# A change to a kernel

A Trainium2 kernel in raw Bass. Each change is traced through the code before it is run; then its result is given, and at the end why.

## The inputs

From the reference program:

~~~python
kernel_name = 'mk_seq_postln_d1_jaxref_r8_51399b'
_drawn_inputs = setup_inputs
def setup_inputs(seed: int=0):
    np.random.seed(seed)
    _w = jnp.asarray
    def _L0_attn_setup():
        import jax, jax.numpy as jnp
        import numpy as np
        import math
        B, S, D_IN, D_KQ, D_OUT = (4, 256, 128, 128, 128)
        key = jax.random.key(seed)
        ks = jax.random.split(key, 7)
        sc = 0.02
        return {'x': jax.random.normal(ks[0], (B, S, D_IN), jnp.float32), 'Wq': jax.random.normal(ks[1], (D_KQ, D_IN), jnp.float32) * sc, 'bq': jax.random.normal(ks[2], (D_KQ,), jnp.float32) * sc, 'Wk': jax.random.normal(ks[3], (D_KQ, D_IN), jnp.float32) * sc, 'bk': jax.random.normal(ks[4], (D_KQ,), jnp.float32) * sc, 'Wv': jax.random.normal(ks[5], (D_OUT, D_IN), jnp.float32) * sc, 'bv': jax.random.normal(ks[6], (D_OUT,), jnp.float32) * sc}
    _L0_attn_in = _L0_attn_setup()
    def _L0_ffn_setup():
        import jax, jax.numpy as jnp
        import numpy as np
        DIM = 128
        INTER = 128
        N_EXPERTS = 8
        TOPK = 2
        N_SHARED = 2
        key = jax.random.key(seed)
        ks = jax.random.split(key, 10)
        s = 0.02
        return {'x': jax.random.normal(ks[0], (4, 256, DIM), dtype=jnp.float32), 'gate_w': jax.random.normal(ks[1], (N_EXPERTS, DIM), dtype=jnp.float32) * s, 'gate_bias': jax.random.normal(ks[2], (N_EXPERTS,), dtype=jnp.float32) * s, 'w1': jax.random.normal(ks[3], (N_EXPERTS, INTER, DIM), dtype=jnp.float32) * s, 'w3': jax.random.normal(ks[4], (N_EXPERTS, INTER, DIM), dtype=jnp.float32) * s, 'w2': jax.random.normal(ks[5], (N_EXPERTS, DIM, INTER), dtype=jnp.float32) * s, 'sw1': jax.random.normal(ks[6], (N_SHARED * INTER, DIM), dtype=jnp.float32) * s, 'sw3': jax.random.normal(ks[7], (N_SHARED * INTER, DIM), dtype=jnp.float32) * s, 'sw2': jax.random.normal(ks[8], (DIM, N_SHARED * INTER), dtype=jnp.float32) * s}
    _L0_ffn_in = _L0_ffn_setup()
    _d = {'L0_attn_x': _L0_attn_in['x'], 'L0_attn_Wq': _L0_attn_in['Wq'], 'L0_attn_bq': _L0_attn_in['bq'], 'L0_attn_Wk': _L0_attn_in['Wk'], 'L0_attn_bk': _L0_attn_in['bk'], 'L0_attn_Wv': _L0_attn_in['Wv'], 'L0_attn_bv': _L0_attn_in['bv'], 'L0_ffn_gate_w': _L0_ffn_in['gate_w'], 'L0_ffn_gate_bias': _L0_ffn_in['gate_bias'], 'L0_ffn_w1': _L0_ffn_in['w1'], 'L0_ffn_w3': _L0_ffn_in['w3'], 'L0_ffn_w2': _L0_ffn_in['w2'], 'L0_ffn_sw1': _L0_ffn_in['sw1'], 'L0_ffn_sw3': _L0_ffn_in['sw3'], 'L0_ffn_sw2': _L0_ffn_in['sw2']}
    _x0 = _d['L0_attn_x']
    _d['L0_attn_x'] = jax.random.normal(jax.random.fold_in(jax.random.key(seed), 1), (2, 1024, 128), dtype=_x0.dtype)
    del _x0
    return _d
def setup_inputs(seed=0):
    import zlib
    import numpy as np
    out = dict(_drawn_inputs(seed))
    spreads = {}
    factors = {'L0_attn_Wq': 8.0,
     'L0_attn_bq': 8.0,
     'L0_attn_Wk': 8.0,
     'L0_attn_bk': 8.0,
     'L0_attn_Wv': 2.923,
     'L0_ffn_gate_w': 8.0,
     'L0_ffn_gate_bias': 8.0,
     'L0_ffn_w1': 8.0,
     'L0_ffn_w3': 8.0,
     'L0_ffn_w2': 8.0,
     'L0_ffn_sw1': 6.944,
     'L0_ffn_sw3': 6.895,
     'L0_ffn_sw2': 6.903}
    for name, (base, spread) in spreads.items():
        noise = np.random.default_rng([zlib.crc32(name.encode()), seed]).standard_normal(out[name].shape)
        drawn = base * np.exp(spread * noise) if base else spread * noise
        out[name] = jnp.asarray(drawn.astype(out[name].dtype))
    for name, factor in factors.items():
        out[name] = (out[name] * factor).astype(out[name].dtype)
    return out
~~~

## The kernel

This version passes the check below. Parts that the changes do not touch are left out, as marked.

~~~python
import concourse.bass as bass
from concourse import mybir
from contextlib import ExitStack
def attention_moe_block(nc, x, xT_in, w_att, cols_in, rows_in, w1T_in, w3T_in, w2T_in, out):
    f32, f32r, bf16 = mybir.dt.float32, mybir.dt.float32r, mybir.dt.bfloat16
    u32, i32 = mybir.dt.uint32, mybir.dt.int32
    ALU, ACT, AX = mybir.AluOpType, mybir.ActivationFunctionType, mybir.AxisListType
    B, S, D = x.shape
    P = 128
    C = 512
    CT = C // P
    ST = S // P
    NT = B * ST
    NCH = B * S // C
    E = cols_in.shape[1] - 2
    NE = w1T_in.shape[1] // P
    SH = NE - E
    TOPK = 2
    SCALE = float(D) ** -0.5
    EPS = 1e-5
    MASKED = -1e30
    WARM = 9
    assert D == P and S == 2 * C and B == 2 and SH == 2
    MORE = (TOPK * S - 1) // P
    TILES = E + MORE
    FG = E // CT
# ... lines 27 to 34 stand in the diff
    G0 = [sum(len(g) for g in GROUPS[:i]) for i in range(ST + 1)]
    GPS = G0[ST]
    BY_ACT = [0, 1, 1, 1, 0, 1, 1, 1, 0, 1, 0, 1]
    def by_act(n):
        return n >= GPS or BY_ACT[n] == 1
    def groups_of(act, upto):
        return sum(by_act(n) == act for n in range(upto))
    def group_of(g, k):
        return GPS * (g // ST) + G0[g % ST] + k
# ... lines 44 to 54 stand in the diff
        b, k = divmod(n, RG)
# ... lines 56 to 68 stand in the diff
        def sb(name, shape, dt=f32):
            return ctx.enter_context(nc.sbuf_tensor(name, shape, dt))
        def sem(name):
            return ctx.enter_context(nc.semaphore(name))
        ident = sb("ident", [P, P])
        ident16 = sb("ident16", [P, P], bf16)
# ... lines 75 to 89 left out
        ws = [sb(f"ws{n}", [P, SH * P]) for n in "132"]
        we = sb("we", [P, E, 3 * P])
        xs = sb("xs", [P, NT, D])
        xT = sb("xT", [P, B * S])
        kT = sb("kT", [P, B, S])
        qT = sb("qT", [P, B, S])
        v = sb("v", [P, NT, D])
        negmax = sb("negmax", [P, NT])
        rowsum = sb("rowsum", [P, NT])
        rinv = sb("rinv", [P, NT])
# ... lines 100 to 102 left out
        x1 = sb("x1", [P, NT, D])
        x1T = sb("x1T", [P, NCH, C])
        stats = sb("stats", [P, NT, 6])
        mv1 = sb("mv1", [P, NT, 2])
        mv2 = sb("mv2", [P, NT, 2])
        ve1 = sb("ve1", [P, NT])
        ve2 = sb("ve2", [P, NT])
        rstd1 = sb("rstd1", [P, NT])
        rstd2 = sb("rstd2", [P, NT])
        lmax = sb("lmax", [P, CT])
        cent = sb("cent", [P, NCH, CT, E])
        expo = sb("expo", [P, NCH, CT, E])
# ... lines 115 to 120 left out
        chosen = sb("chosen", [P, NCH, TOPK, CT, E])
        any16 = sb("any16", [P, NCH, CT, E], bf16)
        picked = sb("picked", [P, TOPK, CT, E])
        gates = sb("gates", [P, NCH, TOPK, CT])
        slot_no = sb("slot_no", [P, NCH, CT, E])
        slots = sb("slots", [P, NCH, TOPK, CT], i32)
        rows_y = sb("rows_y", [P, NCH, TOPK, CT], i32)
        count = sb("count", [P, B, E], i32)
# ... lines 129 to 136 left out
        table = sb("table", [P, B, 2, MORE], i32)
        skip = sb("skip", [P, B, E])
# ... lines 139 to 141 left out
        row_picked = sb("row_picked", [P, TOPK, CT, E])
        x_in = sb("x_in", [P, RING, CT, D])
        w_in = sb("w_in", [P, WRING, CT, 3 * P])
# ... lines 145 to 147 left out
        y_out = sb("y_out", [P, YRING, CT, D])
        y_back = sb("y_back", [P, NCH, CT, TOPK, D])
        zeros = y_back[:, :, :, :, :].rearrange("p f t k d -> p (f t k d)")[:, 0:REGION // ZEROS]
# ... lines 151 to 155 left out
        ps_t = ctx.enter_context(nc.psum_tensor("ps_t", [P, 2, C], f32))
        ps_z = ctx.enter_context(nc.psum_tensor("ps_z", [P, C], f32))
        ps_m = ctx.enter_context(nc.psum_tensor("ps_m", [P, C], f32))
        consts_ready, warm_ready = sem("consts_ready"), sem("warm_ready")
        pool_step, dve_step = sem("pool_step"), sem("dve_step")
        ld_xT = [sem(f"ld_xT{k}") for k in range(3)]
# ... lines 162 to 168 stand in the diff
        scores_ready, negmax_ready, probs_ready = sem("scores_ready"), sem("negmax_ready"), sem("probs_ready")
        pT_made, pT_by_act, pT_by_dve = sem("pT_made"), sem("pT_by_act"), sem("pT_by_dve")
        z_made, rinv_ready, y1_ready = sem("z_made"), sem("rinv_ready"), sem("y1_ready")
        stats1_ready, mv1_ready = sem("stats1_ready"), sem("mv1_ready")
        var1_ready, rstd1_ready, x1_ready = sem("var1_ready"), sem("rstd1_ready"), sem("x1_ready")
        expo_ready, any_ready = sem("expo_ready"), sem("any_ready")
        slots_ready, table_ready, rows_y_ready = sem("slots_ready"), sem("table_ready"), sem("rows_y_ready")
        zeros_ready, xs_cleared = sem("zeros_ready"), [sem(f"xs_cleared{b}") for b in range(B)]
        scattered = [sem(f"scattered{b}") for b in range(B)]
        x_loaded = [sem(f"x_loaded{k}") for k in range(RING)]
        w_picked = sem("w_picked")
        xsT_made, xsT_ready = sem("xsT_made"), sem("xsT_ready")
        a_made, b_made, silu_ready, h_ready = sem("a_made"), sem("b_made"), sem("silu_ready"), sem("h_ready")
# ... lines 182 to 188 stand in the diff
        @block.sync
        def _(sp):
            sp.dma_start(xT[:, 0:C], xT_in[:, 0:C]).then_inc(ld_xT[0], 16)
            sp.dma_start(xT[:, C:S], xT_in[:, C:S]).then_inc(ld_xT[1], 16)
            sp.dma_start(xs[:, :, :], x.rearrange("b (t p) d -> p (b t) d", p=P)).then_inc(ld_x, 16)
            sp.dma_start(xT[:, S:2 * S], xT_in[:, S:2 * S]).then_inc(ld_xT[2], 16)
# ... lines 195 to 203 stand in the diff
            sp.wait_ge(zeros_ready, 1)
            for b in range(B):
# ... lines 206 to 217 stand in the diff
                rows_in = xs_dram[n // RG]
                if more_no(n) is None:
                    e0 = CT * (n % RG)
                    sp.dma_start(x_in[:, n % RING, :, :],
# ... lines 222 to 245 stand in the diff
            def link(ins):
                steps[0] += 1
                ins.then_inc(pool_step, 1)
                pool.wait_ge(pool_step, steps[0])
            link(nc.gpsimd.memset(ident[:, :], 0.0))
            nc.gpsimd.affine_select(out=ident[:, :], in_=ident[:, :], compare_op=ALU.not_equal, fill=1.0,
# ... lines 252 to 254 left out
                                    base=0, pattern=[[-1, P]], channel_multiplier=1).then_inc(consts_ready, 1)
            link(nc.gpsimd.memset(mask16[:, :], 0.0))
            nc.gpsimd.affine_select(out=mask16[:, :], in_=mask16[:, :], compare_op=ALU.is_ge, fill=MASKED,
                                    base=0, pattern=[[-1, P]], channel_multiplier=1).then_inc(consts_ready, 1)
            link(nc.gpsimd.memset(minus_half[:, :], -0.5))
            def rstd1_tile(g):
# ... lines 261 to 267 stand in the diff
            def xs_with_bv(f):
                if f == 2:
                    pool.wait_ge(ld_rows, 16)
                    pool.wait_ge(ld_x, 16)
                t0, t1 = CT * f, CT * (f + 1)
                nc.gpsimd.tensor_tensor(xs[:, t0:t1, :], xs[:, t0:t1, :],
                                        bv.unsqueeze(1).to_broadcast([P, CT, D]), ALU.add).then_inc(xs_ready, 1)
            def scatter(f, t):
                pool.wait_ge(slots_ready, f + 1)
                if f % 2 == 0 and t == 0:
                    pool.wait_ge(xs_cleared[f // 2], 16)
                for k in range(TOPK):
                    nc.gpsimd.indirect_dma_start(
                        xs_dram[f // 2], bass.IndirectOffsetOnAxis(slots[:, f, k, t:t + 1], 0),
                        x1[:, CT * f + t, :], None).then_inc(scattered[f // 2], 16)
            def gather(f, t):
                if t == 0:
                    b = f // 2
                    pool.wait_ge(rows_y_ready, f + 1)
                    for k in range(YRING):
                        pool.wait_ge(y_stored[k], 16 * len(range(k, RG * (b + 1), YRING)))
                for k in range(TOPK):
# ... lines 290 to 296 stand in the diff
                                         base=0, pattern=[[-1, P]], channel_multiplier=1))
            nc.gpsimd.memset(ones16[:, :], 1.0)
            nc.gpsimd.iota(expert_no[:, :, :], pattern=[[0, CT], [1, E]], base=0, channel_multiplier=0)
            nc.gpsimd.iota(region_no[:, :], pattern=[[S, E]], base=0, channel_multiplier=0)
            nc.gpsimd.iota(row_base[:, :], pattern=[[P - S, E]], base=0, channel_multiplier=0)
# ... lines 302 to 304 left out
            nc.gpsimd.affine_select(out=upto[:, :, :], in_=upto[:, :, :], compare_op=ALU.is_ge, fill=0.0,
                                    base=0, pattern=[[1, E], [-1, E]], channel_multiplier=0).then_inc(consts_ready, 1)
            for g in range(1, NT):
                rstd1_tile(g)
                if g in (3, 5):
# ... lines 310 to 335 stand in the diff
            act.dma_start(cols[:, :], cols_in).then_inc(ld_cols, 16)
            act.dma_start(rows[:, :], rows_in.partition_broadcast(P)).then_inc(ld_rows, 16)
            def kq_out(b, n, src):
                c, q = n // 2, n % 2
                return nc.scalar.activation((qT if q else kT)[:, b, C * c:C * (c + 1)], src, ACT.Identity,
# ... lines 341 to 355 left out
            def pT_out(g):
                for k, (j0, j1) in enumerate(GROUPS[g % ST]):
# ... lines 358 to 362 left out
            def v_later(b, c):
                act.wait_ge(m_made, M[f"v{b}{c}"] + 1)
                t0 = ST * b + CT * c
                nc.scalar.copy(v[:, t0:t0 + CT, :].rearrange("p t d -> p (t d)"), ps_m[:, :]).then_inc(m_free, 1)
            def x1T_out(f):
                act.wait_ge(m_made, M[f"x1T{f}"] + 1)
                nc.scalar.copy(x1T[:, f], ps_m[:, :]).then_inc(m_free, 1)
# ... lines 370 to 372 left out
            def xsT_out(n):
                w = P * tiles_of(n)
# ... lines 375 to 378 left out
            def silu_step(j):
                w = C if STEPS[j][0] == "s" else P * tiles_of(STEPS[j][1])
# ... lines 381 to 384 left out
            def y_group_out(n):
                act.wait_ge(ffn_made, Z["r", n] + 1)
                if n >= YRING:
                    act.wait_ge(y_stored[n % YRING], 16 * (n // YRING))
                w = tiles_of(n)
                nc.scalar.copy(y_out[:, n % YRING, 0:w, :].rearrange("p t d -> p (t d)"),
                               ps_z[:, 0:P * w]).then_inc(z_free, 1)
            def y_store(n):
                b, k = divmod(n, RG)
                w = tiles_of(n)
                act.wait_ge(z_free, Z["r", n] + 1)
                act.dma_start(ys_dram[b][CT * P * k:CT * P * k + P * w, :].rearrange("(t p) d -> p t d", p=P),
                              y_out[:, n % YRING, 0:w, :]).then_inc(y_stored[n % YRING], 16)
            act.wait_ge(warm_ready, 1)
            nc.scalar.activation(act_dummy[:, 0:1], warm[:, 0:1], ACT.Exp)
            act.wait_ge(ld_cols, 16)
            act.wait_ge(watt_ready, 2)
            kq_first(0, ps_s[:, 0, 0:C])
            kq_first(1, ps_s[:, 0, C:2 * C])
            exp(0)
# ... lines 405 to 411 stand in the diff
                if g + 1 < NT:
                    exp(g + 1)
                if g == 0:
                    kq_first(2, ps_z[:, :])
                if g == 1:
# ... lines 417 to 426 left out
                    v_later(1, 1)
                if g == 15:
                    router_exp(2)
                pT_out(g)
                if g == 5:
# ... lines 432 to 438 stand in the diff
                kind, n, s = STEPS[j]
                if kind == "r" and n + 1 < B * RG and n + 1 != RG:
# ... lines 441 to 457 stand in the diff
            steps = [0]
            def link(ins):
                steps[0] += 1
                ins.then_inc(dve_step, 1)
                dve.wait_ge(dve_step, steps[0])
# ... lines 463 to 466 left out
            def pT_out(g):
                for k, (j0, j1) in enumerate(GROUPS[g % ST]):
# ... lines 469 to 474 left out
            def v_out(b, c, src):
                t0 = ST * b + CT * c
                return nc.vector.tensor_tensor(v[:, t0:t0 + CT, :], src.rearrange("p (t d) -> p t d", d=D),
# ... lines 478 to 507 left out
            def router_centre(f):
                dve.wait_ge(m_made, M[f"logits{f}"] + 1)
                lg = ps_m[:, 0:CT * E].rearrange("p (t e) -> p t e", e=E)
                link(nc.vector.tensor_reduce(lmax[:, :], lg, AX.X, ALU.max))
                nc.vector.tensor_tensor(cent[:, f], lg, lmax[:, :].unsqueeze(2).to_broadcast([P, CT, E]),
                                        ALU.subtract).then_inc(m_free, 1)
            def by_choice(ap):
                return ap.unsqueeze(1).to_broadcast([P, TOPK, CT, E])
            def router_top(f):
# ... lines 517 to 531 left out
                for k in range(TOPK):
# ... lines 533 to 538 left out
            def router_slots(f):
                dve.wait_ge(m_made, M[f"rank{f}"] + 1)
                now = ps_m[:, 0:CT * E].rearrange("p (t e) -> p t e", e=E)
                ins = nc.vector.tensor_tensor(slot_no[:, f], now,
                                              region_no[:, :].unsqueeze(1).to_broadcast([P, CT, E]), ALU.add)
                if f % 2 == 0:
                    ins.then_inc(m_free, 1)
                    dve.wait_ge(m_free, M[f"rank{f}"] + 1)
                else:
                    link(ins)
                link(nc.vector.tensor_tensor(picked[:, :, :, :], chosen[:, f], by_choice(slot_no[:, f]), ALU.mult))
                with nc.allow_low_precision("whole numbers below 2**24"):
                    nc.vector.tensor_reduce(slots[:, f], picked[:, :, :, :], AX.X, ALU.add).then_inc(slots_ready, 1)
            def router_counts(b):
                nc.vector.tensor_scalar(count[:, b, :], ps_m[:, CT * E:CT * E + E], -1.0, 0.0,
                                        ALU.add, ALU.max).then_inc(m_free, 1)
            def tile_table(b):
# ... lines 556 to 566 left out
                nc.vector.tensor_scalar(table[:, b, 1, :], tile_e[:, :], float(E - 1), None, ALU.min)
# ... lines 568 to 571 left out
                nc.vector.tensor_scalar(table[:, b, 0, :], tile_in[:, :], float(E * S), None,
                                        ALU.min).then_inc(table_ready, 1)
            def y_skip(b):
                link(nc.vector.tensor_tensor(skip[:, b, :], tile_end[:, :], n_tiles[:, :], ALU.subtract))
                link(nc.vector.scalar_tensor_tensor(skip[:, b, :], skip[:, b, :], float(P), skip_base[:, :],
                                                    ALU.mult, ALU.add))
            def y_rows(f):
                def by_tile(ap):
                    return ap.unsqueeze(1).to_broadcast([P, CT, E])
                nc.vector.tensor_tensor(row[:, :, :], slot_no[:, f], by_tile(row_base[:, :]), ALU.add)
                link(nc.vector.tensor_tensor(rank[:, :, :], slot_no[:, f], by_tile(region_no[:, :]), ALU.subtract))
                link(nc.vector.scalar_tensor_tensor(skipped[:, :, :], rank[:, :, :], float(P), by_tile(skip[:, f // 2, :]),
                                                    ALU.is_ge, ALU.mult))
                link(nc.vector.tensor_tensor(row[:, :, :], row[:, :, :], skipped[:, :, :], ALU.add))
                link(nc.vector.tensor_tensor(row_picked[:, :, :, :], chosen[:, f], by_choice(row[:, :, :]), ALU.mult))
                with nc.allow_low_precision("whole numbers below 2**24"):
                    nc.vector.tensor_reduce(rows_y[:, f], row_picked[:, :, :, :], AX.X, ALU.add).then_inc(rows_y_ready, 1)
            def h_step(j):
                w = C if STEPS[j][0] == "s" else P * tiles_of(STEPS[j][1])
                dve.wait_ge(silu_ready, j + 1)
                dve.wait_ge(b_made, j + 1)
                if j >= 4:
                    dve.wait_ge(ffn_made, Z[STEPS[j - 4][0:2]] + 1)
                nc.vector.tensor_tensor(h[:, j % 4, 0:w], silu[:, j % 2, 0:w], ps_s[:, j % 2, C:C + w],
                                        ALU.mult).then_inc(h_ready, 1)
            def pick_w(m):
                n = group_no(m)
                b, k = divmod(m, MG)
                if m == 0:
                    dve.wait_ge(ld_we, 48)
# ... lines 602 to 611 stand in the diff
            def shared_sum(f):
                dve.wait_ge(ffn_made, Z["s", f] + 1)
# ... lines 614 to 621 stand in the diff
                        g = CT * f + t
                        last = nc.vector.scalar_tensor_tensor(y2[:, g, :], y_back[:, f, t, k, :],
                                                              gates[:, f, k, t:t + 1], y2[:, g, :], ALU.mult, ALU.add)
                    link(last)
            def norm2_stats(f, t0=0, t1=CT):
                g0, g1 = CT * f + t0, CT * f + t1
                for g in range(g0, g1):
                    last = nc.vector.bn_stats(stats[:, g, :], y2[:, g, :])
                link(last)
                for g in range(g0, g1):
# ... lines 632 to 638 stand in the diff
                                                   ALU.subtract, ALU.mult)
                last.then_inc(o_ready, 1)
            nc.vector.memset(warm[:, :], 0.0).then_inc(warm_ready, 1)
            nc.vector.memset(zeros, 0.0).then_inc(zeros_ready, 1)
            dve.wait_ge(ld_watt, 16)
            nc.vector.tensor_scalar(watt[:, P:2 * P], watt[:, P:2 * P], SCALE, None, ALU.mult).then_inc(watt_ready, 1)
            dve.wait_ge(ld_cols, 16)
            nc.vector.tensor_scalar(bqk[:, 0:1], bqk[:, 0:1], SCALE, None, ALU.mult).then_inc(watt_ready, 1)
            row_max(0)
            dve.wait_ge(ld_rows, 16)
            dve.wait_ge(v_made, 1)
            v_out(0, 0, ps_t[:, 0, :]).then_inc(v_ready, 1)
# ... lines 651 to 659 stand in the diff
                    router_centre(2)
                if g + 1 < NT:
                    row_max(g + 1)
                if g == 6:
                    router_centre(0)
# ... lines 665 to 670 stand in the diff
                    norm1_mean(g - 1)
                    norm1_var(g - 1)
                if g >= 2:
                    norm1_apply(g - 2)
# ... lines 675 to 733 stand in the diff
            def project(b, n, to):
                c, q = n // 2, n % 2
                if n < 4:
                    return mm(to, watt[:, P * q:P * (q + 1)], xT[:, S * b + C * c:S * b + C * (c + 1)],
                              start=True, stop=True)
# ... lines 739 to 748 left out
            def scores(g):
                b, i = divmod(g, ST)
# ... lines 751 to 767 left out
            def transpose_probs(g):
                pe.wait_ge(probs_ready, g + 1)
                for k, (j0, j1) in enumerate(GROUPS[g % ST]):
# ... lines 771 to 780 left out
            def attend(g):
                b, i = divmod(g, ST)
# ... lines 783 to 801 left out
            def transpose_x1(f):
                pe.wait_ge(x1_ready, CT * (f + 1))
                pe.wait_ge(m_free, M[f"x1T{f}"])
                for t in range(CT):
                    last = nc.tensor.transpose(ps_m[:, P * t:P * (t + 1)], x1[:, CT * f + t, :], ident[:, :])
                last.then_inc(m_made, 1)
# ... lines 808 to 812 left out
            def ranks(f):
                pe.wait_ge(any_ready, f + 1)
                pe.wait_ge(m_free, M[f"rank{f}"])
                now = any16[:, f].rearrange("p t e -> p (t e)")
                mm(ps_m[:, 0:CT * E], before16[:, :], now, start=True, stop=False)
                for k in range(1, CT):
                    last = mm(ps_m[:, E * k:E * CT], ones16[:, :], now[:, 0:E * (CT - k)], start=False,
                              stop=k == CT - 1 and f % 2 == 0)
                if f % 2:
                    for t in range(CT):
                        mm(ps_m[:, 0:CT * E], ones16[:, :],
                           any16[:, f - 1, t:t + 1, :].to_broadcast([P, CT, E]), start=False, stop=t == CT - 1)
                    for t in range(2 * CT):
                        last = mm(ps_m[:, CT * E:CT * E + E], ones16[:, :], any16[:, f - 1 + t // CT, t % CT, :],
                                  start=t == 0, stop=t == 2 * CT - 1)
                last.then_inc(m_made, 1)
            def transpose_x_in(n):
                pe.wait_ge(x_loaded[n % RING], 16 * x_loads(n))
                if n >= 2:
                    pe.wait_ge(xsT_ready, n - 1)
                else:
                    pe.wait_ge(pT_by_act, groups_of(True, B * GPS))
                    pe.wait_ge(pT_by_dve, groups_of(False, B * GPS))
                for t in range(tiles_of(n)):
                    last = nc.tensor.transpose(ps_t[:, n % 2, P * t:P * (t + 1)], x_in[:, n % RING, t, :],
                                               ident[:, :])
                last.then_inc(xsT_made, 1)
            def weights_there(n):
                if more_no(n) is None:
                    pe.wait_ge(ld_we, 48)
                else:
# ... lines 844 to 850 stand in the diff
                else:
                    pe.wait_ge(probs_ready, NT)
                if kind == "s":
                    pe.wait_ge(m_free, M[f"x1T{n}"] + 1)
                    for w, made in ((0, a_made), (1, b_made)):
                        pe.wait_ge(ld_ws[w], 16)
                        mm(ps_s[:, j % 2, C * w:C * (w + 1)], ws[w][:, P * s:P * (s + 1)], x1T[:, n], start=True,
                           stop=True).then_inc(made, 1)
                    return
                pe.wait_ge(xsT_ready, n + 1)
                weights_there(n)
                for w, made in ((0, a_made), (1, b_made)):
                    for t in range(tiles_of(n)):
                        last = mm(ps_s[:, j % 2, C * w + P * t:C * w + P * (t + 1)],
# ... lines 865 to 872 stand in the diff
                    return
                pe.wait_ge(h_ready, j + 1)
                use = Z[kind, n]
                if use:
                    pe.wait_ge(z_free, use)
                else:
                    pe.wait_ge(y1_ready, NT)
                if kind == "s":
                    pe.wait_ge(ld_ws[2], 16)
                    for t in range(CT):
                        for k in range(SH):
                            last = mm(ps_z[:, P * t:P * (t + 1)], h[:, (j - 1 + k) % 4, P * t:P * (t + 1)],
                                      ws[2][:, P * k:P * (k + 1)], start=k == 0, stop=k == SH - 1)
                else:
                    for t in range(tiles_of(n)):
# ... lines 888 to 891 left out
            for _ in range(WARM):
# ... lines 893 to 900 left out
            for g in range(NT):
                if g + 1 < NT:
# ... lines 903 to 914 left out
                if g == 5:
                    project_later(1, 4)
                if g == 6:
                    logits(0)
                if g == 7:
# ... lines 920 to 926 stand in the diff
                if g:
                    attend(g - 1)
                transpose_probs(g)
                if g == 5:
                    transpose_x1(0)
                if g == 6:
# ... lines 933 to 967 stand in the diff
    import numpy as np
    import concourse.bacc as bacc
    from concourse import mybir as mb
    from concourse.bass_utils import run_bass_kernel_spmd
    x = np.asarray(L0_attn_x)
    B, S, D = x.shape
    up = lambda shared, routed: np.concatenate(
        [np.asarray(shared), np.asarray(routed).reshape(-1, D)], axis=0).T
    down = np.concatenate(
        [np.asarray(L0_ffn_sw2).reshape(D, -1, D).transpose(2, 1, 0), np.asarray(L0_ffn_w2).transpose(2, 0, 1)],
        axis=1).reshape(D, -1)
    ins = {
        "x": x,
        "xT": x.reshape(B * S, D).T,
# ... lines 982 to 984 left out
        "w1T": up(L0_ffn_sw1, L0_ffn_w1),
        "w3T": up(L0_ffn_sw3, L0_ffn_w3),
        "w2T": down,
# ... lines 988 to 990 left out
    for name, a in ins.items():
        a = np.ascontiguousarray(a)
        arrays[f"in_{name}_dram"] = a
        args.append(nc.dram_tensor(f"in_{name}_dram", a.shape, mb.dt.from_np(a.dtype), kind="ExternalInput").ap())
    args.append(nc.dram_tensor("out_0_dram", (B, S, D), mb.dt.from_np(x.dtype), kind="ExternalOutput").ap())
# ... lines 996 to 998 left out
~~~

## The check

Each version is built for the chip and then run in the instruction-level simulator with its race detector on. The run must end, and the outputs must be finite and agree with the reference within bounds. A version can fail by a data race, a semaphore race, a deadlock, NaN or inf, wrong values, a read of memory that it has not written, or a refusal by the build. The simulator fills memory that was never written with NaN and refuses most reads of bytes that still belong to an earlier tile.

## Change 1, to the kernel above

~~~diff
--- before.py
+++ after.py
@@ -27,8 +27,8 @@
     MG = -(-MORE // CT)
     RG = FG + MG
     RING = 7
-    WRING = 6
-    YRING = 3
+    WRING = 4
+    YRING = 4
     REGION = E * S + P
     ZEROS = 4
     GROUPS = [[(j0, min(j0 + CT, i + 1)) for j0 in range(0, i + 1, CT)] for i in range(ST)]
@@ -44,11 +44,14 @@
     M_USES = ["q01", "v01", "k10", "q10", "v10", "x1T0", "logits0", "k11", "q11", "rank0", "v11", "x1T1",
               "logits1", "rank1", "x1T2", "logits2", "rank2", "x1T3", "logits3", "rank3"]
     M = {name: n for n, name in enumerate(M_USES)}
-    STEPS = ([("s", 0, s) for s in range(SH)] + [("r", n, 0) for n in range(B * RG)]
-             + [("s", f, s) for f in (1, 2, 3) for s in range(SH)])
+    STEPS = ([("s", 0, s) for s in range(SH)] + [("r", n, 0) for n in range(RG)]
+             + [("s", 1, s) for s in range(SH)] + [("r", n, 0) for n in range(RG, B * RG)]
+             + [("s", f, s) for f in (2, 3) for s in range(SH)])
     STEP_OF = {(kind, n, s): j for j, (kind, n, s) in enumerate(STEPS)}
-    Z_USES = [("s", 0)] + [("r", n) for n in range(B * RG)] + [("s", f) for f in (1, 2, 3)]
+    Z_USES = ([("s", 0)] + [("r", n) for n in range(RG)] + [("s", 1)] + [("r", n) for n in range(RG, B * RG)]
+              + [("s", 2), ("s", 3)])
     Z = {use: n for n, use in enumerate(Z_USES)}
+    PARTS = [(0, CT), (CT, 2 * CT), (2 * CT, 3 * CT), (3 * CT, NT - 2), (NT - 2, NT - 1), (NT - 1, NT)]
     def tiles_of(n):
         return CT if n % RG < FG else min(CT, MORE - CT * (n % RG - FG))
     def more_no(n):
@@ -56,13 +59,8 @@
         return MG * b + k - FG if k >= FG else None
     def group_no(m):
         return RG * (m // MG) + FG + m % MG
-    def kindr(j):
-        return {2:1,3:2,4:3,5:4,9:5,10:6,11:7,12:8}.get(j)
     def x_loads(n):
         return sum(1 if more_no(k) is None else tiles_of(k) for k in range(n % RING, n + 1, RING))
-    def w_loads(m):
-        return sum(tiles_of(group_no(k)) for k in range(m % WRING, m + 1, WRING))
-    w_all = nc.dram_tensor("w_all_scratch", (E, P, 3 * P), f32, kind="Internal").ap()
     xs_dram = [nc.dram_tensor(f"xs_scratch{b}", (REGION, D), f32, kind="Internal").ap() for b in range(B)]
     ys_dram = [nc.dram_tensor(f"ys_scratch{b}", (TILES * P, D), f32, kind="Internal").ap() for b in range(B)]
     with ExitStack() as ctx:
@@ -162,7 +160,7 @@
         ld_watt, ld_cols, ld_rows, ld_x = sem("ld_watt"), sem("ld_cols"), sem("ld_rows"), sem("ld_x")
         xs_ready = sem("xs_ready")
         ld_ws = [sem(f"ld_ws{n}") for n in "132"]
-        w_all_made, ld_we = sem("w_all_made"), sem("ld_we")
+        ld_we = sem("ld_we")
         watt_ready = sem("watt_ready")
         kq_made, kq_ready, v_made, v_ready = sem("kq_made"), sem("kq_ready"), sem("v_made"), sem("v_ready")
         m_made, m_free = sem("m_made"), sem("m_free")
@@ -182,7 +180,7 @@
         ffn_made, z_free = sem("ffn_made"), sem("z_free")
         y_out_ready = sem("y_out_ready")
         y_stored = [sem(f"y_stored{k}") for k in range(YRING)]
-        gathered = [[sem(f"gathered{f}{k}") for k in range(2)] for f in range(NCH)]
+        gathered = [[sem(f"gathered{f}{t}") for t in range(CT)] for f in range(NCH)]
         y2_ready = sem("y2_ready")
         var2_ready, rstd2_ready, o_ready, stored = sem("var2_ready"), sem("rstd2_ready"), sem("o_ready"), sem("stored")
         block = ctx.enter_context(nc.Block())
@@ -195,9 +193,6 @@
             for n in range(3):
                 sp.dma_start(ws[n][:, :], (w1T_in, w3T_in, w2T_in)[n][:, 0:SH * P]).then_inc(ld_ws[n], 16)
             for n in range(3):
-                sp.dma_start(w_all.rearrange("e p c -> p e c")[:, :, P * n:P * (n + 1)],
-                             (w1T_in, w3T_in, w2T_in)[n][:, SH * P:NE * P].rearrange("p (e c) -> p e c", c=P)
-                             ).then_inc(w_all_made, 16)
                 sp.dma_start(we[:, :, P * n:P * (n + 1)],
                              (w1T_in, w3T_in, w2T_in)[n][:, SH * P:NE * P].rearrange("p (e c) -> p e c", c=P)
                              ).then_inc(ld_we, 16)
@@ -206,12 +201,6 @@
                 sp.dma_start(xs_dram[b].rearrange("(p r) d -> p (r d)", p=P).rearrange("p (z c) -> p z c", z=ZEROS),
                              zeros.unsqueeze(1).to_broadcast([P, ZEROS, REGION // ZEROS])
                              ).then_inc(xs_cleared[b], 16)
-            def entries(n, kind, most):
-                b, k = divmod(more_no(n), MG)
-                _, values = nc.values_load_multi_w_load_instructions(
-                    table[0:1, b, kind, CT * k:CT * k + tiles_of(n)], engines=[mybir.EngineType.SP], min_val=0,
-                    max_val=most, skip_runtime_bounds_check_because="the table is made with min against this most")
-                return values
             def load_x(n):
                 if n >= RING:
                     sp.wait_ge(xsT_made, n - RING + 1)
@@ -222,24 +211,27 @@
                                  rows_in[0:E * S, :].rearrange("(e s) d -> e s d", s=S)[e0:e0 + CT, 0:P, :]
                                  .rearrange("e p d -> p e d")).then_inc(x_loaded[n % RING], 16)
                     return
-                for t, r in enumerate(entries(n, 0, REGION - P)):
+                b, k = divmod(more_no(n), MG)
+                _, first_rows = nc.values_load_multi_w_load_instructions(
+                    table[0:1, b, 0, CT * k:CT * k + tiles_of(n)], engines=[mybir.EngineType.SP], min_val=0,
+                    max_val=REGION - P,
+                    skip_runtime_bounds_check_because="the table is made with min against this most")
+                for t, r in enumerate(first_rows):
                     sp.dma_start(x_in[:, n % RING, t, :], rows_in[bass.ds(r, P), :]).then_inc(x_loaded[n % RING], 16)
-            def store(f, part=0, parts=1):
-                sp.wait_ge(o_ready, f + part + 1)
-                t0, t1 = CT * f + CT // parts * part, CT * f + CT // parts * (part + 1)
+            def store(k):
+                sp.wait_ge(o_ready, k + 1)
+                t0, t1 = PARTS[k]
                 sp.dma_start(out.rearrange("b (t p) d -> p (b t) d", p=P)[:, t0:t1, :], o[:, t0:t1, :]
                              ).then_inc(stored, 16)
-            sp.wait_ge(w_all_made, 48)
             for b in range(B):
-                sp.wait_ge(table_ready, b + 1)
                 sp.wait_ge(scattered[b], 16 * NT // B * TOPK)
                 for k in range(RG):
+                    if k == FG:
+                        sp.wait_ge(table_ready, b + 1)
                     load_x(RG * b + k)
-            for f in range(NCH - 1):
-                store(f)
-            store(NCH - 1, 0, 2)
-            store(NCH - 1, 1, 2)
-            sp.wait_ge(stored, 16 * (NCH + 1))
+            for k in range(len(PARTS)):
+                store(k)
+            sp.wait_ge(stored, 16 * len(PARTS))
         @block.gpsimd
         def _(pool):
             steps = [0]
@@ -261,7 +253,8 @@
                 pool.wait_ge(var1_ready, g + 1)
                 nc.gpsimd.tensor_tensor(rstd1[:, g:g + 1], ve1[:, g:g + 1], minus_half[:, 0:1],
                                         ALU.pow).then_inc(rstd1_ready, 1)
-            def rstd2_tiles(k, t0, t1):
+            def rstd2_tiles(k):
+                t0, t1 = PARTS[k]
                 pool.wait_ge(var2_ready, k + 1)
                 nc.gpsimd.tensor_tensor(rstd2[:, t0:t1], ve2[:, t0:t1], minus_half[:, 0:t1 - t0],
                                         ALU.pow).then_inc(rstd2_ready, 1)
@@ -290,7 +283,7 @@
                     nc.gpsimd.indirect_dma_start(
                         y_back[:, f, t, k, :], None, ys_dram[f // 2],
                         bass.IndirectOffsetOnAxis(rows_y[:, f, k, t:t + 1], 0)
-                        ).then_inc(gathered[f][t // 2], 16)
+                        ).then_inc(gathered[f][t], 16)
             rstd1_tile(0)
             link(nc.gpsimd.memset(before16[:, :], 0.0))
             link(nc.gpsimd.affine_select(out=before16[:, :], in_=before16[:, :], compare_op=ALU.is_ge, fill=1.0,
@@ -310,26 +303,26 @@
                     xs_with_bv(g // 2 + 1)
                 if ST <= g < ST + CT:
                     scatter(0, g - ST)
-                if g == NT - 3:
-                    scatter(1, 0)
+                if g in (NT - 4, NT - 3):
+                    scatter(1, 2 * (g - NT + 4))
+                    scatter(1, 2 * (g - NT + 4) + 1)
                 if g == NT - 2:
-                    for t in range(1, CT):
-                        scatter(1, t)
-            for f in (2, 3):
-                for t in range(CT):
-                    scatter(f, t)
-            for f in (0, 1, 2):
+                    scatter(2, 0)
+            for t in range(1, CT):
+                scatter(2, t)
+            for t in range(CT):
+                scatter(3, t)
+            for f in (0, 1):
                 for t in range(CT):
                     gather(f, t)
-            rstd2_tiles(0, 0, CT)
-            rstd2_tiles(1, CT, 2 * CT)
-            for t in (0, 1):
+            rstd2_tiles(0)
+            for t in range(CT):
+                gather(2, t)
+            rstd2_tiles(1)
+            for t in range(CT):
                 gather(3, t)
-            rstd2_tiles(2, 2 * CT, 3 * CT)
-            for t in (2, 3):
-                gather(3, t)
-            rstd2_tiles(3, 3 * CT, 3 * CT + 2)
-            rstd2_tiles(4, 3 * CT + 2, NT)
+            for k in range(2, len(PARTS)):
+                rstd2_tiles(k)
         @block.scalar
         def _(act):
             act.dma_start(watt[:, :], w_att).then_inc(ld_watt, 16)
@@ -405,7 +398,7 @@
             for g in range(NT):
                 if g == 7:
                     kq_later(1, 2)
-                if g == 11:
+                if g == 10:
                     x1T_out(1)
                 if g == 14:
                     x1T_out(2)
@@ -432,7 +425,7 @@
                     x1T_out(0)
                 if g == 6:
                     router_exp(0)
-                if g == 12:
+                if g == 11:
                     router_exp(1)
             nc.scalar.activation(act_dummy[:, 1:2], warm[:, 0:1], ACT.Silu)
             for j in range(len(STEPS)):
@@ -441,17 +434,15 @@
                     xsT_out(n + 1)
                 silu_step(j)
                 if j == 1:
+                    x1T_out(3)
                     nc.scalar.activation(act_dummy[:, 2:3], warm[:, 0:1], ACT.Exp)
-                    x1T_out(3)
                     router_exp(3)
                     nc.scalar.activation(act_dummy[:, 3:4], warm[:, 0:1], ACT.Silu)
                     xsT_out(0)
-                if STEPS[j - 1][0] == "r" and STEPS[j - 1][1] != RG - 1:
+                if j and STEPS[j - 1][0] == "r":
                     y_group_out(STEPS[j - 1][1])
                     y_store(STEPS[j - 1][1])
-                if kind == "r" and n == RG - 1:
-                    y_group_out(n)
-                    y_store(n)
+                if (kind, n, s) == ("s", 1, SH - 1):
                     xsT_out(RG)
         @block.vector
         def _(dve):
@@ -602,10 +593,10 @@
                 if m >= WRING:
                     dve.wait_ge(ffn_made, Z["r", group_no(m - WRING)] + 1)
                 dve.wait_ge(table_ready, b + 1)
-                _, values = nc.values_load_multi_w_load_instructions(
+                _, experts = nc.values_load_multi_w_load_instructions(
                     table[0:1, b, 1, CT * k:CT * k + tiles_of(n)], engines=[mybir.EngineType.DVE], min_val=0,
                     max_val=E - 1, skip_runtime_bounds_check_because="the table is made with min against this most")
-                for t, e in enumerate(values):
+                for t, e in enumerate(experts):
                     last = nc.vector.tensor_copy(w_in[:, m % WRING, t, :],
                                                  we[:, bass.ds(e, 1), :].rearrange("p e c -> p (e c)"))
                 last.then_inc(w_picked, 1)
@@ -614,8 +605,8 @@
                 nc.vector.tensor_tensor(y2[:, CT * f:CT * (f + 1), :], ps_z[:, :].rearrange("p (t d) -> p t d", d=D),
                                         x1[:, CT * f:CT * (f + 1), :], ALU.add).then_inc(z_free, 1)
             def routed_sum(f, t0=0, t1=CT):
-                for k in range(t0 // 2, t1 // 2):
-                    dve.wait_ge(gathered[f][k], 16 * 2 * TOPK)
+                for t in range(t0, t1):
+                    dve.wait_ge(gathered[f][t], 16 * TOPK)
                 dve.wait_ge(z_free, Z["s", f] + 1)
                 for k in range(TOPK):
                     for t in range(t0, t1):
@@ -632,7 +623,8 @@
                     last = nc.vector.bn_aggr(mv2[:, g, :], stats[:, g, :])
                 link(last)
                 nc.vector.tensor_scalar(ve2[:, g0:g1], mv2[:, g0:g1, 1], EPS, None, ALU.add).then_inc(var2_ready, 1)
-            def norm2_apply(k, g0, g1):
+            def norm2_apply(k):
+                g0, g1 = PARTS[k]
                 dve.wait_ge(rstd2_ready, k + 1)
                 for g in range(g0, g1):
                     last = nc.vector.tensor_scalar(o[:, g, :], y2[:, g, :], mv2[:, g, 0:1], rstd2[:, g:g + 1],
@@ -651,9 +643,9 @@
             for g in range(NT):
                 if g == 9:
                     router_slots(0)
-                if g == 12:
+                if g == 11:
                     router_centre(1)
-                if g == 14:
+                if g == 13:
                     router_slots(1)
                     router_counts(0)
                 if g == 15:
@@ -665,6 +657,8 @@
                 norm1_rinv(g)
                 if g == 2:
                     v_later(0, 1)
+                if g == 15:
+                    router_top(2)
                 if g >= 1:
                     norm1_sum(g - 1)
                     norm1_stats(g - 1)
@@ -675,59 +669,77 @@
                 pT_out(g)
                 if g == 7:
                     router_top(0)
-                if g == 12:
+                if g == 11:
                     router_top(1)
-                if g == 14:
-                    tile_table(0)
-                if g == 15:
-                    router_top(2)
+            router_slots(2)
             norm1_sum(NT - 1)
             norm1_stats(NT - 1)
             norm1_mean(NT - 1)
             norm1_var(NT - 1)
             norm1_apply(NT - 2)
-            router_slots(2)
+            h_step(0)
             norm1_apply(NT - 1)
-            for j in range(len(STEPS)):
-                h_step(j)
-                if j == 1:
-                    router_centre(3)
-                    router_top(3)
-                    shared_sum(0)
-                if j == 2:
-                    router_slots(3)
-                    router_counts(1)
-                    y_skip(0)
-                if j == 3:
-                    tile_table(1)
-                    y_skip(1)
-                if 4 <= j < 4 + NCH:
-                    y_rows(j - 4)
-                if 1 <= j <= 8:
-                    pass
-                if kindr(j):
-                    pick_w(kindr(j)-1)
-                if STEPS[j] == ("r", B * RG - 1, 0):
-                    routed_sum(0)
-                    norm2_stats(0)
-                if STEPS[j] == ("s", 2, 0):
-                    shared_sum(1)
-                    routed_sum(1)
-                    norm2_stats(1)
-                if STEPS[j] == ("s", 3, 0):
-                    shared_sum(2)
+            tile_table(0)
+            h_step(1)
+            router_centre(3)
+            router_top(3)
+            shared_sum(0)
+            router_slots(3)
+            router_counts(1)
+            h_step(2)
+            pick_w(0)
+            h_step(3)
+            pick_w(1)
+            y_skip(0)
+            h_step(4)
+            pick_w(2)
+            h_step(5)
+            pick_w(3)
+            y_rows(0)
+            h_step(6)
+            y_rows(1)
+            h_step(7)
+            tile_table(1)
+            y_skip(1)
+            h_step(8)
+            pick_w(4)
+            h_step(9)
+            pick_w(5)
+            shared_sum(1)
+            h_step(10)
+            y_rows(2)
+            h_step(11)
+            pick_w(6)
+            y_rows(3)
+            h_step(12)
+            pick_w(7)
+            h_step(13)
+            h_step(14)
+            h_step(15)
+            routed_sum(0)
+            norm2_stats(0)
+            h_step(16)
+            h_step(17)
+            routed_sum(1)
+            norm2_stats(1)
+            h_step(18)
+            shared_sum(2)
+            h_step(19)
+            norm2_apply(0)
+            norm2_apply(1)
             shared_sum(3)
-            norm2_apply(0, 0, CT)
-            norm2_apply(1, CT, 2 * CT)
             routed_sum(2)
             norm2_stats(2)
             routed_sum(3, 0, 2)
             norm2_stats(3, 0, 2)
-            norm2_apply(2, 2 * CT, 3 * CT)
-            routed_sum(3, 2, 4)
-            norm2_stats(3, 2, 4)
-            norm2_apply(3, 3 * CT, 3 * CT + 2)
-            norm2_apply(4, 3 * CT + 2, NT)
+            norm2_apply(2)
+            routed_sum(3, 2, 3)
+            norm2_stats(3, 2, 3)
+            norm2_apply(3)
+            routed_sum(3, 3, 4)
+            norm2_stats(3, 3, 4)
+            norm2_apply(4)
+            norm2_apply(5)
         @block.tensor
         def _(pe):
             mm = nc.tensor.matmul
@@ -844,7 +856,7 @@
                     pe.wait_ge(w_picked, more_no(n) + 1)
             def weights(n, t):
                 return we[:, CT * (n % RG) + t, :] if more_no(n) is None else w_in[:, more_no(n) % WRING, t, :]
-            def up(j, between=None):
+            def up(j):
                 kind, n, s = STEPS[j]
                 if j >= 2:
                     pe.wait_ge(h_ready, j - 1)
@@ -865,8 +877,6 @@
                                   weights(n, t)[:, P * w:P * (w + 1)], xsT[:, n % 2, P * t:P * (t + 1)],
                                   start=True, stop=True)
                     last.then_inc(made, 1)
-                    if w == 0 and between:
-                        between()
             def down(j):
                 kind, n, s = STEPS[j]
                 if kind == "s" and s == 0:
@@ -920,7 +930,7 @@
                     project_later(1, 3)
                 if g == 9:
                     project_later(1, 5)
-                if g == 11:
+                if g == 10:
                     transpose_x1(1)
                 if g == 14:
                     transpose_x1(2)
@@ -933,35 +943,31 @@
                     project_later(1, 2)
                 if g == 8:
                     ranks(0)
-                if g == 11:
+                if g == 10:
                     logits(1)
-                if g == 13:
+                if g == 12:
                     ranks(1)
                 if g == 14:
                     logits(2)
+            ranks(2)
             attend(NT - 1)
             for j in range(len(STEPS)):
                 kind, n, s = STEPS[j]
                 if j == 2:
+                    transpose_x1(3)
                     logits(3)
-                    down(1)
                     transpose_x_in(0)
                     transpose_x_in(1)
                 if kind == "r" and 0 < n and n + 1 < B * RG and n + 1 != RG:
                     transpose_x_in(n + 1)
+                if kind == "r" and n == RG:
+                    transpose_x_in(RG)
+                    down(j - 1)
+                up(j)
+                if j > 1 and not (kind == "r" and n == RG):
+                    down(j - 1)
                 if j == 2:
-                    up(j, lambda: ranks(3))
-                else:
-                    up(j)
-                if j == 0:
-                    ranks(2)
-                if j == 1:
-                    transpose_x1(3)
-                if j > 2 and not (kind == "r" and n == RG):
-                    down(j - 1)
-                if kind == "r" and n + 1 == RG:
-                    down(j)
-                    transpose_x_in(RG)
+                    ranks(3)
             down(len(STEPS) - 1)
 def kernel(L0_attn_x, L0_attn_Wq, L0_attn_bq, L0_attn_Wk, L0_attn_bk, L0_attn_Wv, L0_attn_bv, L0_ffn_gate_w,
            L0_ffn_gate_bias, L0_ffn_w1, L0_ffn_w3, L0_ffn_w2, L0_ffn_sw1, L0_ffn_sw3, L0_ffn_sw2):
~~~

### Trace

1. The diff in order.
 - WRING 6→4 (`w_in`, `w_picked`); YRING 3→4 (`y_out`, `y_stored`).
 - STEPS and Z_USES move ("s",1) between r5 and r6; PARTS is new.
 - `kindr`, `w_loads`, `w_all` and `w_all_made` go.
 - `gathered` becomes one semaphore per tile.
 - SP: `w_all` DMAs and `entries` go, `table_ready` is waited at k == FG, stores follow PARTS.
 - Pool: scatters come earlier, rstd2 goes by PARTS.
 - ACT: x1T1 and router_exp(1) are a group earlier, x1T3 comes before the Exp dummy, `y_group_out` is always one step late, xsT_out(RG) comes after step ("s",1,1).
 - DVE: router work moves, and the FFN sequence is unrolled.
 - PE: x1T1, logits1, rank1 and rank2 move; the j loop is reordered (`ps_t`, `ps_m`, `ps_z`, `xsT_made`, `ffn_made`).

2. Numbers: E=8, CT=4, ST=8, NT=16, NCH=4, MORE=15, FG=2, MG=4, RG=6. STEPS has 20 entries: s0 at 0-1, r0..r5 at 2-7, s1 at 8-9, r6..r11 at 10-15, s2 at 16-17, s3 at 18-19. Z: s0=0, r0..r5=1..6, s1=7, r6..r11=8..13, s2=14, s3=15.

3. Does `w_in` with four slots get overwritten early? `pick_w(4)` waits `ffn_made >= Z["r",2]+1 = 4`, which is down(4), issued at j=5. It stands after h_step(8), so the wait can be met. m=5, 6, 7 wait for 5, 6, 7 likewise. Each pick precedes the up that needs it: m=0 after h_step(2) for j=4, m=7 after h_step(12) for j=15. The slots are guarded.

4. Does `y_out` hold with four slots? `y_group_out(n)` waits `y_stored[n%4] >= 16*(n//4)`. The first gather waits for range(k,6,4): 2, 2, 1, 1 stores for k=0..3. ACT writes r5 at j=8 and r11 at j=16. PE's down(7) is at j=8 and down(15) at j=16, after the matching ups. This closes.

5. Can the first FFN steps deadlock? up(0) and up(1) run, and h_step(0) precedes norm1_apply(15). PE at j=2 waits `x1_ready >= 16` in transpose_x1(3). ACT has finished silu_step(1) before x1T_out(3), then makes expo 3 and xsT_out(0). up(2) and down(1) follow; DVE takes logits(3), router_top(3) and shared_sum(0), and ranks(3) feeds router_slots(3). No cycle appears.

6. Is `ps_m` order kept? PE order is x1T1 and logits1 at g=10, rank1 at 12, x1T2 and logits2 at 14, rank2 after the loop, then x1T3, logits3, rank3, which matches M_USES. transpose_x1(1) at g=10 needs x1 of tile 7, applied by DVE at g=9. The guard of ACT's v_later(1,1), which must precede x1T_out(1), lies in left-out lines.

7. The s1 block: down(9) waits `z_free >= 7`, whose seventh increment is y_group_out(5) at ACT j=8. shared_sum(1), after h_step(9), waits `ffn_made >= 8`, made by down(9). `ps_z` stays ordered.

8. What order do the x_in transposes take at j=10? There kind="r", n=6. The first condition is `0 < n and n + 1 < B * RG and n + 1 != RG`: 6>0, 7<12, 7≠6, so `transpose_x_in(7)` is issued. Only then does `if kind == "r" and n == RG` issue `transpose_x_in(RG)`, group 6. In the old code group 6 was transposed at the end of step n=5, before group 7. The PE order is now 0..5, 7, 6, 8..11.

9. Are there waits that restore the order? transpose_x_in(7) waits `x_loaded[0] >= 32` and `xsT_ready >= 6`, the latter met by xsT_out(0..5), the last at ACT j=6. It writes `ps_t[:, 1]` and takes `xsT_made` from 6 to 7. transpose_x_in(6) waits its load and `xsT_ready >= 5`, already true, writes `ps_t[:, 0]`, and takes `xsT_made` to 8.

10. What does ACT do with that count? After step ("s",1,1) it runs xsT_out(6), and at j=10 xsT_out(7). The body is partly left out, but `xsT_made` has one increment per group and is the only signal of a transpose; a wait in group order for group 6 is a count of 7. That count now arrives from group 7. ACT then reads `ps_t[:, 0]` for group 6 while PE, with nothing holding it, transposes group 6 into the same bank. A PE write and an ACT read of one bank and quadrant are unordered; the Trainium skill's PSUM page says such a pair collides and is not arbitrated. A stricter count of 8 for group 6 is not what a formula in n yields for the other groups.

11. Could something stop the run before j=10? PE needs up(9) and h_step(7), both reachable by steps 5 and 7. x loads for groups 6 and 7 wait for `scattered[1]` at 256, which is 8 tiles × 2 × 16, and for group 7 also `xsT_made >= 1`. They arrive, so j=10 is reached.

12. Tail: `routed_sum` waits 32 per tile, matching two gathers. PARTS gives six o_ready, six rstd2_ready and six stores. norm2_stats makes var2_ready in the order f0, f1, f2, (12,14), 14, 15, matching PARTS. SP's later `table_ready` wait still precedes the k=2 load. All close.

13. Weighing: the ring sizes, z order and tail hold. The swapped transposes of groups 7 and 6 leave ACT's read of `ps_t[:, 0]` unordered with PE's write on every schedule. Stale values in xsT for group 6 would be a later consequence, so the race detector is expected to speak first. The forecast is a data race on `ps_t`.

Verdict before the run: it fails with a data race (chance of passing: 4 in 100).

### Result

The version failed with a data race.

~~~text
PsumBankConflict: PSUM bank conflict (core 0): Activation READ(ps_t) and the earlier PE WRITE(ps_t) both use PSUM bank 4, partitions 0-31, and nothing orders them: the earlier instruction is PE instruction #405 and engine Activation is only synchronized with PE instructions through #401.
Prior Instruction I-2547 :  PE Matmult out=[dt.float32@ps_t_set+384:[[1024, 128], [1, 128]]] in=[dt.float32@ident_set:[[128, 128], [1, 128]], dt.float32@x_in_set+3456:[[3584, 128], [1, 128]]] start_tensor_calc=True stop_tensor_calc=True is_transpose=True tile_size=(128, 128) tile_position=(0, 0)  update:S[xsT_made]++1
Current Instruction I-827 : ACT TensorCopy wait:S[b_made]>=7 out=[dt.float32@xsT_set:[[1024, 128], [1, 512]]] in=[dt.float32@ps_t_set:[[1024, 128], [1, 512]]]  update:S[xsT_ready]++1
~~~

## Trying a fix

Steps 8 to 10 found it. `x_in_set+3456` is slot 6, tile 3, hence group 6; its PE write #405 follows group 7's transpose, which met ACT's count. ACT, ordered only through #401, copies `ps_t[:, 0]`. Group 6 must be transposed first; ACT's printed order already ascends.

~~~diff
--- before.py
+++ after.py
@@ -959,9 +959,9 @@
                     transpose_x_in(0)
                     transpose_x_in(1)
-                if kind == "r" and 0 < n and n + 1 < B * RG and n + 1 != RG:
-                    transpose_x_in(n + 1)
                 if kind == "r" and n == RG:
                     transpose_x_in(RG)
                     down(j - 1)
+                if kind == "r" and 0 < n and n + 1 < B * RG and n + 1 != RG:
+                    transpose_x_in(n + 1)
                 up(j)
                 if j > 1 and not (kind == "r" and n == RG):
~~~

At j=10 PE now transposes group 6, runs down(9), then transposes group 7, so `xsT_made` reaches 7 and 8 in group order. down(9) needs h_step(9) and y_group_out(5), neither of which waits for group 7; up(10) still follows both transposes. No count or space changes. The remaining risk is a fault in the routed steps after j=10 or in the tail that this race hid, which the recount does not find. Chance of passing: 88 in 100.

The patched version passed the check.

The pass confirms that transposing group 6 before group 7 ends the conflict, with no deadlock or later fault behind it; the patched version was not run on a chip. This cures the fault. Group 7's transpose now stands behind `down(j - 1)`; moving only `transpose_x_in(RG)` ahead, with `down(j - 1)` after both, would also restore the order. That group 7's increment met ACT's count rests on left-out lines of `xsT_out`.

## Why change 1 failed

Deciding rule: a counting semaphore names no group, so the count that a reader waits for must not be reachable before its own producer has finished. This comes from the code. Before the change, `transpose_x_in(RG)` at the end of step n = 5 kept that order.

A chip could be harmed: the skill's PSUM page says a TensorE write meeting a ScalarE read in one bank and quadrant raises an error and mostly corrupts the read. Without overlap, ACT could copy old contents (not run).

The trace in hindsight. The forecast was right. Step 8 decided it, by running both conditions at n = 6; steps 9 and 10 carried it to `ps_t[:, 0]`.

Step 10 rested on the left-out wait in `xsT_out`; the message shows that ACT was not ordered after group 6's last transpose, whatever the exact wait. Step 6 left `v_later(1,1)` before `x1T_out(1)` open. The patched version keeps those lines, so the simulator accepts them.

To carry over. When producers that share one counting semaphore are reordered, list the producer's issue order at the special index and compare it with the consumer's order, increment by increment; a swapped pair can leave every count reachable and still let a reader start on the wrong producer's signal, unless that reader waits for a count that also needs its own producer.
